# A change to a kernel

A Trainium2 kernel in raw Bass. Each change is traced through the code before it is run; then its result is given, and at the end why.

## The inputs

From the reference program:

~~~python
kernel_name = 'mk_gnn_ffn_d1_gnn_r8_6e23d5'
~~~

The reference program's inputs, by name, type and shape:

~~~text
x: float32 [6250, 256]
src: int32 [100000]
dst: int32 [100000]
edge_attr_256: float32 [100000, 256]
L0_gnn_W1: float32 [512, 256]
L0_gnn_b1: float32 [256]
L0_gnn_W2: float32 [256, 256]
L0_gnn_b2: float32 [256]
L0_gnn_W3: float32 [256, 256]
L0_gnn_b3: float32 [256]
L0_ffn_W_fx: float32 [256, 512]
L0_ffn_b_fx: float32 [512]
L0_ffn_W_x: float32 [256, 512]
L0_ffn_b_x: float32 [512]
L0_ffn_W_slice: float32 [64, 64]
L0_ffn_b_slice: float32 [64]
L0_ffn_W_q: float32 [64, 64]
L0_ffn_W_k: float32 [64, 64]
L0_ffn_W_v: float32 [64, 64]
L0_ffn_W_out: float32 [512, 256]
L0_ffn_b_out: float32 [256]
L0_ffn_temperature: float32 [1, 8, 1, 1]
~~~

## The kernel

This version passes the check below. Parts that the changes do not touch are left out, as marked.

~~~python
from contextlib import ExitStack
import concourse.bass as bass
from concourse import mybir
F32 = mybir.dt.float32
BF16 = mybir.dt.bfloat16
I32 = mybir.dt.int32
U16 = mybir.dt.uint16
ALU = mybir.AluOpType
ACT = mybir.ActivationFunctionType
AX = mybir.AxisListType
P = 128
UNROLL = 4
WINDOW = 64
ROWS_PER_PART = 2
GROUP = P * ROWS_PER_PART
CHUNK_GROUPS = 4
CHUNK_PAIRS = CHUNK_GROUPS // 2
# ... lines 18 to 23 stand in the diff
WHOLE = 40
PAIRED = 84
def past(t, n):
    return not isinstance(t, int) or t >= n
def before(t, n):
    return not isinstance(t, int) or t < n
def sums_ahead(c, groups):
    if isinstance(c, int):
# ... lines 32 to 57 left out
def build(nc, x, dst, edges, w1, b1, w2, b2, w3, b3, w_fx, b_fx, w_x, b_x, w_slice, b_slice,
          w_q, w_k, w_v, w_out, b_out, temperature, out):
    N, F = x.shape
    E = edges.shape[0]
    KF = F // P
    H = temperature.shape[1]
    D, G = w_slice.shape
    S = H * G
    PAIRS = S // P
    TILES = -(-N // P)
# ... lines 68 to 73 left out
    CHUNK_EDGES = CHUNK_GROUPS * GROUP
# ... lines 75 to 84 left out
    SCALE = float(D) ** -0.5
    assert F == KF * P and P == 2 * G and D == G and S == 512 and AGG >= N + WINDOW
    assert LAST_EDGES % ROWS_PER_PART == 0 and 2 * EDGE_TRIPS == TILES - 1
    MLP_CHUNKS = (TILES - 1) // 4
    with ExitStack() as ctx:
        def sb(name, shape, dt=F32):
            return ctx.enter_context(nc.sbuf_tensor(name, shape, dt))
        def sem(name):
            return ctx.enter_context(nc.semaphore(name))
        x_sb = sb("x_sb", [P, TILES, F])
        big = sb("big", [P, KF * AGG + KF * NPAD])
        agg = big[:, 0:KF * AGG].rearrange("p (h n) -> p h n", h=KF)
        h1x = big[:, KF * AGG:].rearrange("p (h n) -> p h n", h=KF)
        sw_t = big[:, 0:PAIRS * NPAD].bitcast(U16).rearrange("p (t h n) -> p t h n", t=TILES, h=2)
# ... lines 99 to 101 left out
        ring_mem = sb("ring_mem", [P, UNROLL * CHUNK_GROUPS * ROWS_PER_PART * F])
        ring = ring_mem[:, :].rearrange("p (s g k f) -> p s g k f", s=UNROLL, g=CHUNK_GROUPS, k=ROWS_PER_PART)
        ring8 = ring_mem[:, :].rearrange("p (s t f) -> p s t f", s=UNROLL, t=SUBTILES)
        def part(start, size):
            return ring_mem[:, start:start + size]
        h1_t = part(0, 1024).rearrange("p (m n) -> p m n", m=KF)
        h2_t = part(1024, 1024).rearrange("p (m n) -> p m n", m=KF)
# ... lines 109 to 135 stand in the diff
        side = sb("side", [P, 3072])
        hot = side[:, 0:UNROLL * SUBTILES * WINDOW].rearrange("p (b t n) -> p b t n", b=UNROLL, t=SUBTILES)
        win_sb = side[:, 2048:3072].rearrange("p (b n) -> p b n", b=2)
# ... lines 139 to 141 left out
        m_blk = side[:, 2048:3072].rearrange("p (j n) -> p j n", j=PAIRS)
        halves = side[:, 2048:3072].bitcast(U16).rearrange("p (b h n) -> p b h n", b=2, h=2)
        early = side[:, 0:2048].rearrange("p (b n) -> p b n", b=UNROLL)
        w2_sb = part(5376, 512).rearrange("p (k n) -> p k n", k=KF)
        w3_sb = part(5888, 512).rearrange("p (k n) -> p k n", k=KF)
        xn = sb("xn", [P, UNROLL, F])
        xo = xn
        vw = xn[:, :, :]
        ln_t = sb("ln_t", [P, KF, 2 * P])
        w1a_sb = sb("w1a_sb", [P, KF, F])
        wx = [part(4096, 512), part(7424, 512)]
        wx_t = part(6400, 1024).rearrange("p (k j n) -> p k j n", k=KF, j=PAIRS)
        bx_rep = side[:, 2048:2560].rearrange("p (j n) -> p j n", j=PAIRS)
        fold_mem = part(7936, 256)
        blk_s = fold_mem[:, 0:128]
        bx_col = fold_mem[:, 128:132]
        bsl_bc = fold_mem[:, 132:196]
# ... lines 159 to 165 stand in the diff
        base_col = sb("base_col", [P, 7])
        base_one, base_two, base_few = base_col[0:WHOLE, 0:1], base_col[0:PAIRED - WHOLE, 1:3], base_col[0:FEW, 3:7]
        far_col = sb("far_col", [P, 1])
        far_one = sb("far_one", [P, 1])
        zero = sb("zero", [P, 1])
        far_i = sb("far_i", [1, 2], I32)
        b1_sb = sb("b1_sb", [P, KF])
        b2_sb = sb("b2_sb", [P, KF])
        half = sb("half", [P, UNROLL])
        row_no = sb("row_no", [P, 1])
        row_ok = sb("row_ok", [P, 1])
        bn6 = sb("bn6", [P, UNROLL, 6])
        mv1 = sb("mv1", [P, 2, 2])
        var_e = sb("var_e", [P, UNROLL])
        rstd1 = sb("rstd1", [P, 2])
        shift1 = sb("shift1", [P, 2])
        minus = sb("minus", [P, 2])
        mv4 = sb("mv4", [P, UNROLL, 2])
        eps = sb("eps", [P, UNROLL])
        mean2 = sb("mean2", [P, TILES])
        rstd2 = sb("rstd2", [P, TILES])
        carrier = sb("carrier", [P, 1])
        mx = sb("mx", [P, UNROLL, H])
        sm = sb("sm", [P, UNROLL, H])
        rc = sb("rc", [P, UNROLL, H])
        g_iota = side[:, 0:512]
        g_hot = part(2048, 2048).rearrange("p (k n) -> p k n", k=UNROLL)
        g_dst = part(4608, SUBTILES).bitcast(I32)
        g_abs = part(4616, SUBTILES)
        g_cov = part(4624, SUBTILES)
        g_win = part(4632, SUBTILES)
        ps = ctx.enter_context(nc.psum_tensor("ps", [P, 8, 512], F32))
# ... lines 198 to 207 left out
        late_in = sem("late_in")
        dst_clear = sem("dst_clear")
        consts = sem("consts")
# ... lines 211 to 238 left out
        l1_psum = sem("l1_psum")
# ... lines 240 to 250 left out
        fold_v = sem("fold_v")
# ... lines 252 to 256 left out
        biased = sem("biased")
# ... lines 258 to 261 left out
        recip_ready = sem("recip_ready")
        sw_ready = sem("sw_ready")
        xn_used = sem("xn_used")
        split_ready = sem("split_ready")
        turned = [sem(f"turned{b}") for b in range(2)]
        sw_summed = sem("sw_summed")
        att_v = sem("att_v")
        att_a = sem("att_a")
# ... lines 270 to 275 stand in the diff
        y_ready = sem("y_ready")
        y_out = [sem(f"y_out{q}") for q in range(2)]
        block = ctx.enter_context(nc.Block())
# ... lines 279 to 283 left out
        def _(sp):
            def chunk_rows(c, groups):
                rows = edges[bass.ds(c * CHUNK_EDGES, CHUNK_EDGES), :]
                return rows.rearrange("(g p k) f -> p g (k f)", g=groups, p=P) if groups > 1 else rows.rearrange(
# ... lines 288 to 304 left out
            def chunk(c, s, i, groups):
# ... lines 306 to 318 left out
                if isinstance(c, int) and c == 0:
                    rest_of_dst()
                if isinstance(c, int) and c == 3:
# ... lines 322 to 333 left out
            sp.dma_start(w1b_sb, w1[F:2 * F, :].rearrange("(k p) n -> p k n", p=P)).then_inc(w1b_in, 16)
            for k in range(KF):
                sp.dma_start(wx[k], w_x[k * P:(k + 1) * P, :]).then_inc(fold_in, 16)
            sp.dma_start(b3_bc, b3.rearrange("(a n) -> a n", a=1).broadcast_to([P, F])).then_inc(b3_in, 16)
            sp.dma_start(bx_col, b_x.rearrange("(j p) -> p j", p=P), allow_slow_non_contiguous=True).then_inc(fold_in, 16)
            sp.dma_start(bsl_bc, b_slice.rearrange("(a g) -> a g", a=1).broadcast_to([P, G])).then_inc(fold_in, 16)
            sp.dma_start(temp_bc, temperature.rearrange("a h b c -> a (h b c)").broadcast_to([P, H])
                         ).then_inc(fold_in, 16)
            sp.wait_ge(blk_clear, 1)
            for hh in range(2):
                sp.dma_start(blk_s[hh * D:(hh + 1) * D, hh * G:(hh + 1) * G], w_slice).then_inc(fold_in, 16)
# ... lines 345 to 377 left out
                sp.wait_ge(gen_group, CHUNKS + 1)
            sp.wait_ge(win_psum, CHUNKS)
            sp.wait_ge(fold_t, 1)
# ... lines 381 to 393 stand in the diff
                                       halves[:, s % 2].rearrange("p h n -> p (h n)")).then_inc(turned[s % 2], 16)
            run_steps(sp, turn_tile, TILES, 1, MLP_CHUNKS - 1)
            def store(t, s, i):
# ... lines 397 to 400 left out
                elif isinstance(t, int) and t == TILES - 1:
# ... lines 402 to 407 left out
        def _(pool):
            pool.memset(zero[:, :], 0.0).then_inc(agg_clear, 1)
            pool.memset(dst_few[0:FEW, TAIL_GROUPS * GROUP:CHUNK_EDGES], 0).then_inc(dst_clear, 1)
            pool.memset(ident[:, :], 0.0).then_inc(consts, 1)
            pool.wait_ge(consts, 1)
            pool.affine_select(out=ident[:, :], in_=ident[:, :], compare_op=ALU.not_equal, fill=1.0, base=0,
                               pattern=[[-1, P]], channel_multiplier=1).then_inc(consts, 1)
            pool.iota(iota_w[:, :], [[1, WINDOW]], base=0, channel_multiplier=0,
                      allow_small_or_imprecise_dtypes=True).then_inc(consts, 1)
# ... lines 417 to 429 stand in the diff
                pool.wait_ge(step_sem, count)
                pool.tensor_tensor(dest, var_e[:, 0:n], half[:, 0:n], ALU.pow).then_inc(done, 1)
            def ln_pair(i, n):
# ... lines 433 to 435 left out
                pool.tensor_tensor(var_e[:, 0:n], mv1[:, 0:n, 1], eps[:, 0:n], ALU.add)
                pool.tensor_tensor(shift1[:, 0:n], mv1[:, 0:n, 0], minus[:, 0:n], ALU.mult).then_inc(var1_ready, 1)
# ... lines 438 to 440 left out
                pool.tensor_tensor(shift1[:, 0:n], shift1[:, 0:n], rstd1[:, 0:n], ALU.mult).then_inc(rstd1_ready, 1)
# ... lines 442 to 449 left out
            def add_b3(i, n):
                pool.tensor_tensor(tiles_of(i * 4, n), tiles_of(i * 4, n),
                                   b3_bc.unsqueeze(1).broadcast_to([P, n, F]), ALU.add).then_inc(xb3_ready, 1)
            def rstd_chunk(i, n):
                rstd(mv4[:, 0:n, 1], rstd2[:, bass.ds(i * 4, n)], n, mv2_ready, i * 4 + n, var2_ready,
# ... lines 455 to 460 stand in the diff
                pool.wait_ge(rstd2_ready, i)
                rstd_chunk(i, 4)
            add_b3(MLP_CHUNKS, 1)
# ... lines 464 to 466 left out
            pool.memset(sw_sum, 0.0).then_inc(sw_summed, 1)
            def soft_step(t, s, i):
                if before(t, TILES):
                    pool.wait_ge(max_ready, t + 1)
                    v = soft[:, s, :].rearrange("p (h g) -> p h g", h=H)
                    pool.tensor_tensor(v, v, mx[:, s, :].unsqueeze(2).broadcast_to([P, H, G]),
                                       ALU.subtract).then_inc(shifted, 1)
# ... lines 474 to 479 stand in the diff
                    pool.tensor_tensor(sw_sum, sw_sum, soft[:, (s - 1) % UNROLL, :], ALU.add).then_inc(sw_summed, 1)
            run_steps(pool, soft_step, TILES + 1, 1, (TILES - 1) // UNROLL - 1)
# ... lines 482 to 491 stand in the diff
                pool.tensor_tensor(xo[:, s, :], x_sb[:, bass.ds(t, 1), :].rearrange("p a f -> p (a f)"),
                                   bout_bc, ALU.add).then_inc(xo_ready, 1)
            run_steps(pool, residual, TILES, 1, MLP_CHUNKS - 1)
        @block.scalar
        def _(act):
            act.dma_start(w1a_sb[:, :, :], w1[0:F, :].rearrange("(k p) n -> p k n", p=P)).then_inc(mlp_in, 16)
            act.dma_start(b1_sb[:, :], b1.rearrange("(m p) -> p m", p=P), allow_slow_non_contiguous=True).then_inc(mlp_in, 16)
            act.dma_start(b2_sb[:, :], b2.rearrange("(m p) -> p m", p=P), allow_slow_non_contiguous=True).then_inc(mlp_in, 16)
            act.wait_ge(agg_clear, 1)
            act.activation(big[:, 0:CLEAR_A], zero[:, 0:1].broadcast_to([P, CLEAR_A]), ACT.Copy).then_inc(agg_clear, 1)
            act.wait_ge(mlp_in, 16 * 3)
            def norm_rows(i, n):
                act.wait_ge(rstd1_ready, i + 1)
                for a in range(n):
                    act.activation(xn[:, a, :], x_sb[:, bass.ds(i * 2 + a, 1), :].rearrange("p a f -> p (a f)"),
                                   ACT.Identity, bias=shift1[:, a:a + 1], scale=rstd1[:, a:a + 1]).then_inc(xn1_ready, 1)
            def copy_ln_t(i, n, bank):
                act.wait_ge(ln_tp, i + 1)
                act.activation(ln_t[:, :, 0:n * P], ps[:, bank, :].rearrange("p (k c) -> p k c", k=KF)[:, :, 0:n * P],
                               ACT.Copy).then_inc(ln_t_ready, 1)
            def copy_h1x(i, n, m, bank):
                act.wait_ge(h1x_psum, i * 2 + (m + 1))
                act.activation(h1x[:, m, bass.ds(i * 2 * P, n * P)], ps[:, bank, m * 256:m * 256 + n * P],
                               ACT.Identity, bias=b1_sb[:, m:m + 1]).then_inc(h1x_ready, 1)
            def evacuate(c, s, i, groups):
                cols = groups // 2 * F
                act.wait_ge(win_psum, c + 1)
                act.activation(win_sb[:, s % 2, 0:cols], ps[:, SUM_BANKS[s % 2], 0:cols], ACT.Copy).then_inc(win_ready, 1)
                if past(c, UNROLL):
                    if s == 0:
                        norm_rows(i - 1, 2)
                    elif s == 1:
                        copy_ln_t(i - 1, 2, 4)
                    elif s == 3:
# ... lines 526 to 532 left out
            for k in range(KF):
                act.activation(wx_t[:, k].rearrange("p j n -> p (j n)"), ps[:, k, :], ACT.Copy).then_inc(wx_ready, 1)
# ... lines 535 to 537 left out
            def relus(i, cols, halves):
                act.wait_ge(h1_sum, i + 1)
                act.activation(h1_t[:, :, 0:cols], h1_t[:, :, 0:cols], ACT.Relu).then_inc(h1_ready, 1)
                act.wait_ge(l2_psum, i + 1)
                for m in range(KF):
                    act.activation(h2_t[:, m, 0:cols], halves[m], ACT.Relu,
# ... lines 544 to 546 left out
            def copy_xn_t(t, b):
                act.wait_ge(tp_ready, t + 1)
                act.activation(xn_t[:, b], ps[:, 2 + b, 0:2 * P].rearrange("p (k n) -> p k n", k=KF),
                               ACT.Copy).then_inc(xn_t_ready, 1)
            def soft_step(t, s, i):
                if past(t, 2):
                    act.wait_ge(sw_ready, t - 1)
                    if past(t, 4):
                        act.wait_ge(turned[s % 2], (i * 2 + s // 2 - 1) * 16)
                    act.activation(halves[:, s % 2], words(soft[:, (s - 2) % UNROLL, :]), ACT.Copy).then_inc(split_ready, 1)
# ... lines 557 to 560 left out
                if before(t, TILES):
                    act.wait_ge(shifted, t + 1)
                    act.activation(soft[:, s, :], soft[:, s, :], ACT.Exp).then_inc(exp_ready, 1)
            copy_xn_t(0, 0)
            relus(MLP_CHUNKS, P, [ps[:, 3, m * P:(m + 1) * P] for m in range(KF)])
            run_steps(act, soft_step, TILES + 2, 2, (TILES - 1) // UNROLL - 2)
            def merge_early(t):
# ... lines 568 to 590 stand in the diff
                if past(t, 2 * UNROLL):
# ... lines 592 to 598 stand in the diff
            done = [0]
            def then(ins):
# ... lines 601 to 603 left out
            def one_hot(c, b):
                where = rel[:, bass.ds(c, 1), :].rearrange("p c t -> p (c t)")
                shape = [P, SUBTILES, WINDOW]
                dve.tensor_tensor(hot[:, b], iota_w[:, :].unsqueeze(1).broadcast_to(shape),
                                  where.unsqueeze(2).broadcast_to(shape), ALU.is_equal).then_inc(hot_ready, 1)
            def relative(rows, base, ids, to):
                n = base.shape[1]
                of = ids[0:rows, :].rearrange("c (g e) -> c g e", g=n)
                dve.wait_ge(prep_v, then(dve.tensor_reduce(base, of, AX.X, ALU.min)))
                dve.wait_ge(prep_v, then(dve.tensor_scalar(base, base, 0.0, float(N), ALU.max, ALU.min)))
                for g in range(n):
                    made = then(dve.tensor_scalar(to[0:rows, :].rearrange("c (g e) -> c g e", g=n)[:, g, :], of[:, g, :],
                                                  base[:, g:g + 1], None, ALU.subtract))
                return made
            def into_table(c0, n, bank):
                return then(dve.tensor_copy(rel[:, c0:c0 + n, :],
                                            ps[:, bank, 0:SUBTILES * n].rearrange("p (t c) -> p c t", c=n)))
            dve.wait_ge(dst0_in, 16)
            relative(WHOLE, base_one, dst_one, rel_one)
            dve.wait_ge(prep_t, 1)
# ... lines 624 to 630 stand in the diff
            dve.wait_ge(dst_in, 16 * 4)
            relative(PAIRED - WHOLE, base_two, dst_two, rel_two)
# ... lines 633 to 635 left out
            def rest_of_table():
# ... lines 637 to 645 left out
                then(dve.tensor_reduce(far_one[:, :], rel[:, :, :].rearrange("p c t -> p (c t)"), AX.X, ALU.max))
            far_reg = []
            def far_flag():
                dve.wait_ge(prep_t, 3)
                dve.wait_ge(prep_v, then(dve.tensor_reduce(far_col[0:1, 0:1], ps[0:1, 5, 0:P], AX.X, ALU.max)))
# ... lines 651 to 663 left out
            def chunk(c, s, i, groups):
                if isinstance(c, int) and c == UNROLL:
# ... lines 666 to 669 left out
                if s == 0:
                    n_regs = min(UNROLL, CHUNKS - c) * groups if isinstance(c, int) else UNROLL * groups
                    dve.load(base_regs[0:n_regs], base_i[0:1, bass.ds(sums_ahead(c, groups), n_regs)])
                    for n, r in enumerate(base_regs[0:n_regs]):
                        base_of[n] = dve.snap(r, min_val=0, max_val=N)
                for g in range(groups if before(c, FULL_CHUNKS) else TAIL_GROUPS):
                    dve.wait_ge(groups_added, sums_ahead(c, groups) + (CREDIT + g))
                    win = agg[:, :, bass.ds(base_of[s * groups + g], WINDOW)]
                    pair = ps[:, TURN_BANKS[s], (g // 2) * F:(g // 2 + 1) * F].rearrange("p (h n) -> p h n", h=KF)
                    dve.tensor_tensor(win, win, pair[:, :, (g % 2) * WINDOW:(g % 2 + 1) * WINDOW],
                                      ALU.add).then_inc(groups_added, 1)
                if isinstance(c, int) and c == UNROLL + 1:
# ... lines 682 to 689 left out
                if isinstance(c, int) and c == FULL_CHUNKS - 2:
# ... lines 691 to 695 left out
            with dve.If(far_reg[0] > 0):
                dve.wait_ge(groups_added, CREDIT + ALL_SUMS)
                dve.wait_ge(fold_t, 1)
                for n in range(512 // WINDOW):
                    dve.tensor_scalar(g_iota[:, n * WINDOW:(n + 1) * WINDOW], iota_w[:, :], float(n * WINDOW), None,
                                      ALU.add).then_inc(gen_v, 1)
# ... lines 702 to 704 left out
                def far_chunk(c, steps):
# ... lines 706 to 708 left out
                    dve.tensor_scalar(g_cov, rel[:, bass.ds(c, 1), :].rearrange("p c t -> p (c t)"),
                                      float(WINDOW), float(4 * AGG), ALU.is_lt, ALU.mult).then_inc(gen_v, 1)
                    dve.wait_ge(gen_v, ahead + 2)
                    dve.tensor_tensor(g_abs, g_abs, g_cov, ALU.add).then_inc(gen_v, 1)
                    for half_of, tiles in enumerate(steps):
                        for w in range(WIDES):
                            turn = half_of * WIDES + w
                            dve.wait_ge(gen_v, ahead + (3 + turn))
                            dve.tensor_scalar(g_win, g_abs, float(w * WIDE), None, ALU.subtract).then_inc(gen_v, 1)
# ... lines 718 to 723 left out
                            last = dve.tensor_tensor(view, view, ps[:, 0:2, 0:WIDE], ALU.add)
# ... lines 725 to 730 left out
            def add_h1(i, cols, bank=0):
                dve.wait_ge(l1_psum, i + 1)
                dve.tensor_tensor(h1_t[:, :, 0:cols], ps[:, bank:bank + 2, 0:cols], h1x[:, :, bass.ds(i * 4 * P, cols)],
                                  ALU.add).then_inc(h1_sum, 1)
            def residual(i, n):
                if past(i, 1):
                    dve.wait_ge(var2_ready, i)
                dve.wait_ge(xb3_ready, i + 1)
                dve.wait_ge(l3_psum, i + 1)
# ... lines 740 to 746 stand in the diff
                                 ).then_inc(bn2_done, 1)
                dve.wait_ge(bn2_done, i * 4 + n)
# ... lines 749 to 753 left out
            def heads(v):
                return v.rearrange("p (h g) -> p h g", h=H)
            folded = [0]
            def fold_step(ins):
                ins.then_inc(fold_v, 1)
# ... lines 759 to 761 left out
            dve.wait_ge(fold_v, fold_step(dve.tensor_scalar(inv_temp, temp_bc, 0.1, 5.0, ALU.max, ALU.min)))
            fold_step(dve.reciprocal(inv_temp, inv_temp))
            fold_step(dve.tensor_copy(bx_rep, bx_col.unsqueeze(2).broadcast_to([P, PAIRS, P])))
            inv_all = inv_temp.unsqueeze(2).broadcast_to([P, H, G])
            dve.wait_ge(h1x_ready, 2 * EDGE_TRIPS)
            add_h1(0, 4 * P, bank=2)
# ... lines 768 to 770 left out
            for k in range(KF):
                fold_step(dve.tensor_tensor(heads(wc[:, k, :]), heads(ps[:, 6 + k, :]), inv_all, ALU.mult))
# ... lines 773 to 775 left out
            dve.wait_ge(fold_v, fold_step(dve.tensor_tensor(heads(c_bc), heads(ps[:, 6, :]),
                                                            bsl_bc.unsqueeze(1).broadcast_to([P, H, G]), ALU.add)))
            fold_step(dve.tensor_tensor(heads(c_bc), heads(c_bc), inv_all, ALU.mult))
# ... lines 779 to 784 left out
            def normalise(t, s):
                if past(t, UNROLL):
                    dve.wait_ge(xn_used, t - UNROLL + 1)
                dve.tensor_scalar(xn[:, s, :], x_sb[:, bass.ds(t, 1), :].rearrange("p a f -> p (a f)"),
                                  mean2[:, bass.ds(t, 1)], rstd2[:, bass.ds(t, 1)], ALU.subtract, ALU.mult
                                  ).then_inc(xn2_ready, 1)
            def soft_step(t, s, i):
                if isinstance(t, int) and t == 1:
                    residual(MLP_CHUNKS, 1)
                if isinstance(t, int) and t == 3:
# ... lines 795 to 797 left out
                if before(t, TILES):
                    dve.wait_ge(logits_ready, t + 1)
                    if past(t, UNROLL):
                        dve.wait_ge(split_ready, t - UNROLL + 1)
                        dve.wait_ge(xn_used, t - UNROLL + 1)
                        dve.wait_ge(sw_summed, t - UNROLL + 2)
                    dve.tensor_tensor(soft[:, s, :], ps[:, s % 2, :], c_bc, ALU.add).then_inc(biased, 1)
                    dve.wait_ge(biased, t + 1)
                    dve.tensor_reduce(mx[:, s, :], heads(soft[:, s, :]), AX.X, ALU.max).then_inc(max_ready, 1)
                if past(t, 1):
                    r = (s - 1) % UNROLL
                    dve.wait_ge(exp_ready, t)
                    dve.tensor_reduce(sm[:, r, :], heads(soft[:, r, :]), AX.X, ALU.add).then_inc(total_ready, 1)
# ... lines 811 to 821 stand in the diff
            normalise(1, 1)
            residual(MLP_CHUNKS - 1, 4)
            dve.wait_ge(fold_v, 7)
            run_steps(dve, soft_step, TILES + 1, 1, (TILES - 1) // UNROLL - 1)
            n_att = [0]
            def att_step(ins):
# ... lines 828 to 883 stand in the diff
                if past(t, UNROLL):
                    dve.wait_ge(y_out[s // 2], i * 16)
                dve.tensor_tensor(o_sb[:, s, :], ps[:, s, 0:F], xo[:, s, :], ALU.add).then_inc(y_ready, 1)
            run_steps(dve, finish, TILES, 1, MLP_CHUNKS - 1)
        @block.tensor
# ... lines 889 to 895 stand in the diff
                       rhs=ident[:, :].unsqueeze(1).broadcast_to([P, blocks, P]), start=True, stop=True)
            def into_columns(rows, groups, of, bank):
                by_tile = of[0:rows, :].rearrange("c (g p k) -> c g k p", g=groups, p=P)
                for t in range(SUBTILES):
                    per = SUBTILES // groups
                    last = tr(ps[:, bank, t * rows:(t + 1) * rows], by_tile[:, t // per, t % per, :],
                              ident[0:rows, 0:rows])
                return last
            def base_row(rows, base, bank, col):
                for g in range(base.shape[1]):
                    tr(ps[0:1, bank, col + g * rows:col + (g + 1) * rows], base[:, g:g + 1], ident[0:rows, 0:rows])
# ... lines 907 to 912 left out
            def far_row():
                tr(ps[0:1, 5, 0:P], far_one[:, 0:1], ident[:, :]).then_inc(prep_t, 1)
            keep_busy(2, 4, 3)
# ... lines 916 to 919 left out
            def window_sums(c, s, i, groups):
# ... lines 921 to 924 left out
                for pair in range(groups // 2):
                    for k in range(per):
                        for side_of in range(2):
# ... lines 928 to 932 left out
                            last = mm(ps[side_of * WINDOW:(side_of + 1) * WINDOW, SUM_BANKS[s % 2],
                                         pair * F:(pair + 1) * F],
# ... lines 935 to 937 left out
            def turn(c, s, groups):
# ... lines 939 to 941 left out
                for pair in range(groups // 2):
                    for h in range(KF):
                        cols = slice(pair * F + h * P, pair * F + (h + 1) * P)
                        last = tr(ps[:, TURN_BANKS[s], cols], win_sb[:, s % 2, cols], ident[:, :])
# ... lines 946 to 1016 left out
            def layer1(i, cols, bank=0):
# ... lines 1018 to 1021 left out
                last.then_inc(l1_psum, 1)
            def layer2(i, cols, halves):
                pe.wait_ge(h1_ready, i + 1)
                for m in range(KF):
                    for k in range(KF):
                        last = mm(halves[m], lhsT=w2_sb[:, k, m * P:(m + 1) * P],
                                  rhs=h1_t[:, k, 0:cols], start=(k == 0), stop=(k == KF - 1))
                last.then_inc(l2_psum, 1)
            def layer3(i, n):
# ... lines 1031 to 1033 left out
                for a in range(n):
                    for k in range(KF):
                        last = mm(ps[:, 4 + a // 2, (a % 2) * F:(a % 2 + 1) * F],
# ... lines 1037 to 1041 left out
            layer1(0, 4 * P, bank=2)
            for m in range(KF):
                first_layer_x(EDGE_TRIPS, 1, m, bank=5 + m)
# ... lines 1045 to 1049 left out
            for j in range(PAIRS):
                for k in range(KF):
                    last = mm(ps[:, 6 + k, j * P:(j + 1) * P], lhsT=wx_t[:, k, j, :], rhs=blk_s, start=True, stop=True)
# ... lines 1053 to 1056 left out
            pe.wait_ge(fold_v, 5)
            for j in range(PAIRS):
                last = mm(ps[:, 6, j * P:(j + 1) * P], lhsT=bx_rep[:, j, :], rhs=blk_s, start=True, stop=True)
# ... lines 1060 to 1068 left out
            def tp_rows(t, s):
                pe.wait_ge(xn2_ready, t + 1)
                for k in range(KF):
                    last = tr(ps[:, 2 + s % 2, k * P:(k + 1) * P], xn[:, s, k * P:(k + 1) * P], ident[:, :])
# ... lines 1073 to 1084 stand in the diff
                        pe.wait_ge(biased, t - 1)
                    for k in range(KF):
# ... lines 1087 to 1092 stand in the diff
                    tp_rows(t + 1, (s + 1) % UNROLL)
            tp_rows(0, 0)
# ... lines 1095 to 1152 stand in the diff
                last.then_inc(y_psum, 1)
            run_steps(pe, project, TILES, 1, MLP_CHUNKS - 1)
# ... lines 1155 to 1168 left out
~~~

## The check

Each version is built for the chip and then run in the instruction-level simulator with its race detector on. The run must end, and the outputs must be finite and agree with the reference within bounds. A version can fail by a data race, a semaphore race, a deadlock, NaN or inf, wrong values, a read of memory that it has not written, or a refusal by the build. The simulator fills memory that was never written with NaN and refuses most reads of bytes that still belong to an earlier tile. The race detector takes semaphore waits and drains, with what follows from them, as order. Queue order serves between TensorE's matmuls and transposes, except in the row-tile case below; on another engine it does not order a compute instruction's write after an earlier compute instruction's read, whatever the distance. It also counts as data races, when nothing orders them, two engines on one PSUM bank and 32-partition quadrant, reads included; two matmuls from different row tiles of one tiling mode into one bank and quadrant; and two Pool instructions in which different Q7 cores both read or both write the same 16 partitions, the cores being counted from each operand's start partition. A wait on an engine's compute instruction covers its earlier compute instructions. Most reads of SBUF or PSUM bytes last written under another tensor's name are refused, padding included.

## Change 1, to the kernel above

~~~diff
--- before.py
+++ after.py
@@ -18,6 +18,7 @@
 SUBTILES = CHUNK_GROUPS * ROWS_PER_PART
 SUM_BANKS = (0, 1)
 TURN_BANKS = (2, 3, 6, 7)
+M_BANKS = (4, 6, 5, 7)
 EPS_LN = 1e-5
 EPS_NORM = 1e-5
 CREDIT = 16
@@ -109,27 +110,24 @@
         wfx_sb = part(2048, 1024).rearrange("p (k n) -> p k n", k=KF)
         wout_sb = part(3072, 1024).rearrange("p (j n) -> p j n", j=PAIRS)
         bout_bc = part(4096, 256)
-        bfx_bc = part(4352, 256).rearrange("p (j c) -> p j c", j=PAIRS)
-        wq_sb = part(4608, 64)
-        wk_sb = part(4672, 64)
-        wv2_sb = part(4736, 128)
+        wqkv = part(4352, 384).rearrange("p (w n) -> p w n", w=3)
+        bfx_col = part(4736, 4)
         sw_sum = part(4864, 512)
         soft = part(5376, 2048).rearrange("p (b n) -> p b n", b=UNROLL)
         xn_t = part(7424, 512).rearrange("p (b k n) -> p b k n", b=2, k=KF)
         b3_bc = sw_sum[:, 0:F]
         s_t = part(0, 1024).rearrange("p (k n) -> p k n", k=KF)
-        tok = part(1024, 256).rearrange("p (j c) -> p j c", j=PAIRS)
-        nb = part(1280, 256).rearrange("p (j c) -> p j c", j=PAIRS)
-        norm = part(7936, 4)
-        rnorm = part(7940, 4)
-        att_mx = part(7944, 8)
-        att_sm = part(7952, 8)
-        att_rc = part(7960, 4)
-        tok_t = part(1536, 512)
-        q_t = part(5376, 512)
-        k_t = part(5888, 512)
+        den = part(1024, 256)
+        raw = part(1280, 256)
+        tok = part(1536, 256)
+        k_t = part(1792, 256)
+        ones = part(7936, P // 2)
+        att_mx = part(8000, 4)
+        att_sm = part(8004, 4)
+        att_rc = part(8008, 4)
+        q_blk = part(5888, 512).rearrange("p (j n) -> p j n", j=PAIRS)
         v_blk = part(6400, 512).rearrange("p (j n) -> p j n", j=PAIRS)
-        att = part(6912, 512)
+        att = part(6912, 256)
         a_blk = part(7424, 512).rearrange("p (j n) -> p j n", j=PAIRS)
         stage = soft
         o_sb = h1_t.rearrange("p m n -> p (m n)").rearrange("p (b f) -> p b f", b=UNROLL)
@@ -159,7 +157,6 @@
         temp_bc = fold_mem[:, 196:204]
         inv_temp = fold_mem[:, 204:212]
         ident = sb("ident", [P, P])
-        ones = sb("ones", [P, 1])
         iota_w = sb("iota_w", [P, WINDOW])
         rel = sb("rel", [P, CHUNKS, SUBTILES])
         base_i = xn[:, 2:4, :].rearrange("p b f -> p (b f)").bitcast(I32)
@@ -270,6 +267,8 @@
         att_t = sem("att_t")
         att_p = sem("att_p")
         att_clear = sem("att_clear")
+        late_clear = sem("late_clear")
+        s_half = sem("s_half")
         staged = sem("staged")
         xo_ready = sem("xo_ready")
         y_psum = sem("y_psum")
@@ -381,13 +380,11 @@
             sp.dma_start(wfx_sb, w_fx.rearrange("(k p) n -> p k n", p=P)).then_inc(late_in, 16)
             sp.dma_start(wout_sb, w_out.rearrange("(j p) n -> p j n", p=P)).then_inc(late_in, 16)
             sp.dma_start(bout_bc, b_out.rearrange("(a n) -> a n", a=1).broadcast_to([P, F])).then_inc(late_in, 16)
-            bfx = b_fx.rearrange("(j h c) -> h j c", h=2, c=D)
-            for hh in range(2):
-                sp.dma_start(bfx_bc[hh * G:(hh + 1) * G], bfx[hh:hh + 1].broadcast_to([G, PAIRS, D])
-                             ).then_inc(late_in, 16)
-                sp.dma_start(wv2_sb[0:D, hh * D:(hh + 1) * D], w_v).then_inc(late_in, 16)
-            sp.dma_start(wq_sb[0:D, :], w_q).then_inc(late_in, 16)
-            sp.dma_start(wk_sb[0:D, :], w_k).then_inc(late_in, 16)
+            sp.dma_start(bfx_col, b_fx.rearrange("(j p) -> p j", p=P), allow_slow_non_contiguous=True).then_inc(late_in, 16)
+            sp.wait_ge(late_clear, 1)
+            for n, w in enumerate((w_q, w_k, w_v)):
+                for hh in range(2):
+                    sp.dma_start(wqkv[hh * D:(hh + 1) * D, n, hh * D:(hh + 1) * D], w).then_inc(late_in, 16)
             def turn_tile(t, s, i):
                 sp.wait_ge(split_ready, t + 1)
                 sp.dma_start_transpose(sw_t[:, bass.ds(t, 1), :, :].rearrange("p t h (j n) -> p (t h j) n", n=P),
@@ -417,13 +414,12 @@
             pool.memset(minus[:, :], -1.0)
             pool.memset(half[:, :], -0.5).then_inc(consts, 1)
             pool.memset(eps[:, :], EPS_LN).then_inc(consts, 1)
-            pool.memset(ones[:, :], 1.0).then_inc(consts, 1)
             pool.iota(row_no[:, :], [[0, 1]], base=0, channel_multiplier=1,
                       allow_small_or_imprecise_dtypes=True).then_inc(consts, 1)
             pool.memset(x_sb[:, TILES - 1, :], 0.0).then_inc(x_clear, 1)
             pool.wait_ge(hot_ready, 1)
             pool.memset(big[:, CLEAR_A:KF * AGG], 0.0).then_inc(agg_clear, 1)
-            pool.wait_ge(consts, 7)
+            pool.wait_ge(consts, 6)
             def rstd(mv, dest, n, ready, tiles_ready, step_sem, done, count):
                 pool.wait_ge(ready, tiles_ready)
                 pool.tensor_tensor(var_e[:, 0:n], mv, eps[:, 0:n], ALU.add).then_inc(step_sem, 1)
@@ -455,6 +451,8 @@
                      rstd2_ready, i + 1)
             add_b3(0, 4)
             add_b3(1, 4)
+            pool.wait_ge(l1_psum, 1)
+            pool.memset(wqkv, 0.0).then_inc(late_clear, 1)
             rstd_chunk(0, 4)
             with pool.Fori(1, MLP_CHUNKS - 1) as i:
                 add_b3(i + 1, 4)
@@ -474,6 +472,8 @@
                 if isinstance(t, int) and t == 0:
                     pool.wait_ge(rstd2_ready, MLP_CHUNKS)
                     rstd_chunk(MLP_CHUNKS, 1)
+                    pool.wait_ge(fold_v, 7)
+                    pool.memset(ones, 1.0).then_inc(att_clear, 1)
                 if past(t, 1) and before(t, TILES + 1):
                     pool.wait_ge(sw_ready, t)
                     pool.wait_ge(sw_summed, t)
@@ -482,10 +482,10 @@
             pool.wait_ge(xn_used, TILES)
             pool.wait_ge(split_ready, TILES)
             pool.wait_ge(sw_summed, TILES + 1)
-            pool.memset(v_blk, 0.0).then_inc(att_clear, 1)
-            pool.memset(a_blk, 0.0).then_inc(att_clear, 1)
-            pool.wait_ge(late_in, 16 * 9)
-            pool.wait_ge(att_t, 8)
+            for blk in (q_blk, v_blk, a_blk):
+                pool.memset(blk, 0.0).then_inc(att_clear, 1)
+            pool.wait_ge(late_in, 16 * 10)
+            pool.wait_ge(att_t, 11)
             def residual(t, s, i):
                 if past(t, UNROLL):
                     pool.wait_ge(y_ready, t - UNROLL + 1)
@@ -568,23 +568,34 @@
                 act.activation(words(early[:, t, :]), sw_t[:, t], ACT.Copy).then_inc(staged, 1)
             act.wait_ge(xn_used, TILES)
             act.activation(s_t[:, 1, :], ps[:, 5, :], ACT.Copy).then_inc(att_a, 1)
+            act.wait_ge(biased, TILES)
+            for b in range(2):
+                act.wait_ge(turned[b], 16 * 2)
+            merge_early(0)
+            merge_early(1)
+            act.wait_ge(att_clear, 4)
+            act.wait_ge(att_p, 1)
+            act.activation(q_blk[0:D, :, 0:G], ps[0:D, 0, 0:PAIRS * G].rearrange("p (j g) -> p j g", j=PAIRS),
+                           ACT.Copy, scale=SCALE).then_inc(att_a, 1)
+            act.wait_ge(att_p, 3)
+            for hh in range(2):
+                act.activation(v_blk[hh * D:(hh + 1) * D, :, hh * G:(hh + 1) * G],
+                               ps[hh * D:(hh + 1) * D, 7, 0:PAIRS * G].rearrange("p (j g) -> p j g", j=PAIRS),
+                               ACT.Copy).then_inc(att_a, 1)
+            act.wait_ge(att_v, 11)
+            act.activation(att, att, ACT.Exp).then_inc(att_a, 1)
+            for b in range(2):
+                act.wait_ge(att_t, 5 + b)
+                act.activation(vw[:, 2 * b:2 * b + 2, :], ps[:, 4 + b, :].rearrange("p (j f) -> p j f", f=F),
+                               ACT.Copy).then_inc(att_a, 1)
             for b in range(2):
                 act.wait_ge(turned[b], 16 * ((TILES + 1 - b) // 2))
-            act.wait_ge(biased, TILES)
-            merge_early(0)
-            merge_early(1)
-            act.wait_ge(att_clear, 2)
-            act.wait_ge(att_p, 1)
-            act.activation(q_t[0:D, :], ps[0:D, 0, :], ACT.Copy, scale=SCALE).then_inc(att_a, 1)
+            act.wait_ge(att_v, 15)
+            for j in (1, 3):
+                act.wait_ge(att_t, 8 + j)
+                act.activation(m_blk[:, j, :], ps[:, M_BANKS[j], 0:F], ACT.Copy, scale=att_rc[:, j:j + 1]).then_inc(att_a, 1)
             merge_early(2)
             merge_early(3)
-            act.wait_ge(att_v, 13)
-            act.activation(att[0:G, :], att[0:G, :], ACT.Exp).then_inc(att_a, 1)
-            act.wait_ge(att_t, 5)
-            act.activation(vw, ps[:, 4:6, :].rearrange("p b (j f) -> p (b j) f", f=F), ACT.Copy).then_inc(att_a, 1)
-            act.wait_ge(att_t, 6)
-            act.activation(a_blk[G:2 * G, :, G:2 * G], ps[G:2 * G, 6, 0:PAIRS * G].rearrange("p (j g) -> p j g", j=PAIRS),
-                           ACT.Copy).then_inc(att_a, 1)
             def stage_step(t, s, i):
                 if not past(t, UNROLL):
                     return
@@ -592,7 +603,7 @@
                     act.wait_ge(y_psum, t - UNROLL + 1)
                 act.activation(words(stage[:, s, :]), sw_t[:, bass.ds(t, 1)].rearrange("p t h n -> p (t h) n"),
                                ACT.Copy).then_inc(staged, 1)
-            act.wait_ge(att_t, 8)
+            act.wait_ge(att_t, 11)
             run_steps(act, stage_step, TILES, 2, MLP_CHUNKS - 2)
         @block.vector
         def _(dve):
@@ -624,7 +635,7 @@
             dve.wait_ge(prep_v, into_table(0, WHOLE, 6))
             for c in range(3):
                 one_hot(c, c)
-            dve.wait_ge(consts, 7)
+            dve.wait_ge(consts, 6)
             dve.tensor_scalar(row_ok[:, :], row_no[:, :], float(LAST_ROWS), None, ALU.is_lt).then_inc(groups_added, CREDIT)
             bases_one = then(dve.tensor_copy(base_i[0:1, 0:2 * WHOLE].rearrange("a (c g) -> a c g", g=2),
                                              ps[0:1, 7, 0:WHOLE].unsqueeze(2).broadcast_to([1, WHOLE, 2])))
@@ -740,7 +751,7 @@
                 rows = tiles_of(i * 4, n)
                 dve.tensor_tensor(rows, rows, ps[:, 4:6, :].rearrange("p b (t f) -> p (b t) f", f=F)[:, 0:n, :],
                                   ALU.add).then_inc(x2_ready, 1)
-                dve.wait_ge(consts, 7)
+                dve.wait_ge(consts, 6)
                 dve.wait_ge(x2_ready, i + 1)
                 for a in range(n):
                     dve.bn_stats(bn6[:, a, :], x_sb[:, bass.ds(i * 4 + a, 1), :].rearrange("p a f -> p (a f)")
@@ -811,11 +822,11 @@
                     dve.wait_ge(total_ready, t)
                     dve.reciprocal(rc[:, r, :], sm[:, r, :]).then_inc(recip_ready, 1)
                     dve.wait_ge(recip_ready, t)
+                    out, by = heads(soft[:, r, :]), rc[:, r, :].unsqueeze(2).broadcast_to([P, H, G])
                     if isinstance(t, int) and t == TILES:
-                        dve.tensor_scalar(rc[:, r, :], rc[:, r, :], row_ok[:, 0:1], None, ALU.mult).then_inc(recip_ready, 1)
-                        dve.wait_ge(recip_ready, t + 1)
-                    dve.tensor_tensor(heads(soft[:, r, :]), heads(soft[:, r, :]),
-                                      rc[:, r, :].unsqueeze(2).broadcast_to([P, H, G]), ALU.mult).then_inc(sw_ready, 1)
+                        dve.scalar_tensor_tensor(out, out, row_ok[:, 0:1], by, ALU.mult, ALU.mult).then_inc(sw_ready, 1)
+                    else:
+                        dve.tensor_tensor(out, out, by, ALU.mult).then_inc(sw_ready, 1)
             dve.wait_ge(rstd2_ready, MLP_CHUNKS - 1)
             dve.wait_ge(fold_t, 3)
             normalise(0, 0)
@@ -828,56 +839,48 @@
                 ins.then_inc(att_v, 1)
                 n_att[0] += 1
                 return n_att[0]
-            dve.wait_ge(xn_used, TILES)
+            def by_pair(v):
+                return v.rearrange("p (j g) -> p j g", j=PAIRS)
+            dve.wait_ge(s_half, 1)
             att_step(dve.tensor_copy(s_t[:, 0, :], ps[:, 4, :]))
+            dve.wait_ge(late_in, 16 * 10)
             dve.wait_ge(att_t, 1)
-            dve.wait_ge(late_in, 16 * 9)
-            n = att_step(dve.tensor_copy(norm, ps[:, 0, 0:PAIRS]))
+            att_step(dve.tensor_scalar(den, ps[:, 0, 0:PAIRS * G], EPS_NORM, None, ALU.add))
+            n_raw = att_step(dve.tensor_tensor(by_pair(raw), by_pair(ps[:, 0, 0:PAIRS * G]),
+                                               bfx_col.unsqueeze(2).broadcast_to([P, PAIRS, G]), ALU.mult))
+            dve.wait_ge(att_v, n_raw)
+            att_step(dve.reciprocal(den, den))
+            for k in range(KF):
+                dve.wait_ge(att_t, 2 + k)
+                n = att_step(dve.tensor_tensor(raw, ps[:, 1 + k, 0:PAIRS * G], raw, ALU.add))
+                dve.wait_ge(att_v, n)
+            att_step(dve.tensor_tensor(tok, raw, den, ALU.mult))
+            dve.wait_ge(att_clear, 4)
+            dve.wait_ge(att_p, 1)
+            att_step(dve.tensor_scalar(q_blk[D:P, :, G:P], by_pair(ps[D:P, 0, 0:PAIRS * G]), SCALE, None, ALU.mult))
+            dve.wait_ge(att_p, 2)
+            att_step(dve.tensor_copy(k_t, ps[:, 3, 0:PAIRS * G]))
+            dve.wait_ge(att_t, 4)
+            scores = by_pair(ps[:, 2, 0:PAIRS * G])
+            n = att_step(dve.tensor_reduce(att_mx, scores, AX.X, ALU.max))
             dve.wait_ge(att_v, n)
-            att_step(dve.tensor_scalar(rnorm, norm, EPS_NORM, None, ALU.add))
-            n = att_step(dve.tensor_tensor(nb, bfx_bc, norm.unsqueeze(2).broadcast_to([P, PAIRS, D]), ALU.mult))
+            att_step(dve.tensor_tensor(by_pair(att), scores, att_mx.unsqueeze(2).broadcast_to([P, PAIRS, G]),
+                                       ALU.subtract))
+            dve.wait_ge(att_a, 5)
+            n_sum = att_step(dve.tensor_reduce(att_sm, by_pair(att), AX.X, ALU.add))
+            dve.wait_ge(att_t, 7)
+            turned_att = ps[0:G, 6, :].rearrange("p (j n) -> p j n", j=PAIRS)
+            for hh in (1, 0):
+                att_step(dve.tensor_copy(a_blk[hh * G:(hh + 1) * G, :, hh * G:(hh + 1) * G],
+                                         turned_att[:, :, hh * G:(hh + 1) * G]))
+            dve.wait_ge(att_v, n_sum)
+            n = att_step(dve.reciprocal(att_rc, att_sm))
             dve.wait_ge(att_v, n)
-            n = att_step(dve.reciprocal(rnorm, rnorm))
-            dve.wait_ge(att_t, 2)
-            tp = ps[:, 1, :].rearrange("p (j c) -> p j c", j=PAIRS)
-            for hh in range(2):
-                rows = slice(hh * G, (hh + 1) * G)
-                n = att_step(dve.tensor_tensor(tok[rows], tp[rows, :, hh * D:(hh + 1) * D], nb[rows], ALU.add))
-            dve.wait_ge(att_v, n)
-            att_step(dve.tensor_tensor(tok, tok, rnorm.unsqueeze(2).broadcast_to([P, PAIRS, D]), ALU.mult))
-            dve.wait_ge(att_t, 3)
-            att_step(dve.tensor_copy(tok_t[0:D, :], ps[0:D, 2, :]))
-            dve.wait_ge(att_clear, 2)
-            dve.wait_ge(att_p, 2)
-            att_step(dve.tensor_copy(k_t[0:D, :], ps[0:D, 1, :]))
-            dve.wait_ge(att_p, 3)
-            vp = ps[:, 3, :].rearrange("p (j n) -> p j n", j=PAIRS)
-            for hh in range(2):
-                rows = slice(hh * D, (hh + 1) * D)
-                n_v = att_step(dve.tensor_copy(v_blk[rows, :, hh * G:(hh + 1) * G], vp[rows, :, hh * G:(hh + 1) * G]))
-            dve.wait_ge(att_t, 4)
-            at3 = att[0:G, :].rearrange("p (h g) -> p h g", h=H)
-            sp3 = ps[0:G, 2, :].rearrange("p (h g) -> p h g", h=H)
-            dve.tensor_reduce(att_mx[0:G, :], sp3, AX.X, ALU.max).then_inc(biased, 1)
-            dve.wait_ge(biased, TILES + 1)
-            att_step(dve.tensor_tensor(at3, sp3, att_mx[0:G, :].unsqueeze(2).broadcast_to([G, H, G]), ALU.subtract))
-            dve.wait_ge(att_a, 3)
-            n = att_step(dve.tensor_reduce(att_sm[0:G, :], at3, AX.X, ALU.add))
-            dve.wait_ge(att_v, n)
-            for hh in range(2):
-                att_step(dve.reciprocal(att_rc[hh * G:(hh + 1) * G, :],
-                                        att_sm[0:G, :].rearrange("p (j h) -> p h j", h=2)[:, hh, :]))
-            dve.wait_ge(att_t, 6)
-            att_step(dve.tensor_copy(a_blk[0:G, :, 0:G],
-                                     ps[0:G, 6, 0:PAIRS * G].rearrange("p (j g) -> p j g", j=PAIRS)))
             for b in range(2):
-                dve.wait_ge(att_t, 7 + b)
-                if b == 0:
-                    dve.wait_ge(att_v, 16)
-                    for half_of in range(2):
-                        dve.wait_ge(turned[half_of], 16 * ((TILES + 1 - half_of) // 2))
-                att_step(dve.tensor_tensor(m_blk[:, 2 * b:2 * b + 2, :], ps[:, 4 + b, :].rearrange("p (j f) -> p j f", f=F),
-                                           att_rc[:, 2 * b:2 * b + 2].unsqueeze(2).broadcast_to([P, 2, F]), ALU.mult))
+                dve.wait_ge(turned[b], 16 * ((TILES + 1 - b) // 2))
+            for j in (0, 2):
+                dve.wait_ge(att_t, 8 + j)
+                att_step(dve.tensor_scalar(m_blk[:, j, :], ps[:, M_BANKS[j], 0:F], att_rc[:, j:j + 1], None, ALU.mult))
             def finish(t, s, i):
                 dve.wait_ge(y_psum, t + 1)
                 dve.wait_ge(xo_ready, t + 1)
@@ -889,7 +892,7 @@
         def _(pe):
             mm = nc.tensor.matmul
             tr = nc.tensor.transpose
-            pe.wait_ge(consts, 7)
+            pe.wait_ge(consts, 6)
             def keep_busy(times, blocks, bank):
                 for _ in range(times):
                     mm(ps[:, bank, 0:blocks * P].rearrange("p (a n) -> p a n", n=P), lhsT=ident[:, :],
@@ -1073,12 +1076,18 @@
                 last.then_inc(tp_ready, 1)
             def soft_step(t, s, i):
                 r = (s - 3) % UNROLL
+                def token_sums(k):
+                    last = mm(ps[:, 4 + k, :], lhsT=xn[:, r, k * P:(k + 1) * P], rhs=soft[:, r, :],
+                              start=isinstance(t, int) and t == 3, stop=isinstance(t, int) and t == TILES + 2)
+                    if k == KF - 1:
+                        last.then_inc(xn_used, 1)
+                    elif isinstance(t, int) and t == TILES + 2:
+                        last.then_inc(s_half, 1)
                 if past(t, 3):
                     pe.wait_ge(sw_ready, t - 2)
-                    for k in range(KF):
-                        last = mm(ps[:, 4 + k, :], lhsT=xn[:, r, k * P:(k + 1) * P], rhs=soft[:, r, :],
-                                  start=isinstance(t, int) and t == 3, stop=isinstance(t, int) and t == TILES + 2)
-                    last.then_inc(xn_used, 1)
+                    token_sums(0)
+                    if not (isinstance(t, int) and t == TILES - 1):
+                        token_sums(1)
                 if before(t, TILES):
                     pe.wait_ge(xn_t_ready, t + 1)
                     if past(t, 2):
@@ -1087,6 +1096,8 @@
                         last = mm(ps[:, s % 2, :], lhsT=xn_t[:, s % 2, k, :], rhs=wc[:, k, :],
                                   start=(k == 0), stop=(k == KF - 1))
                     last.then_inc(logits_ready, 1)
+                if isinstance(t, int) and t == TILES - 1:
+                    token_sums(1)
                 if isinstance(t, int) and t == 0:
                     layer3(MLP_CHUNKS, 1)
                 if before(t, TILES - 1):
@@ -1095,58 +1106,58 @@
             layer2(MLP_CHUNKS, P, [ps[:, 3, m * P:(m + 1) * P] for m in range(KF)])
             pe.wait_ge(fold_v, 7)
             run_steps(pe, soft_step, TILES + 3, 2, (TILES - 1) // UNROLL - 2)
+            pe.wait_ge(late_in, 16 * 10)
+            pe.wait_ge(att_clear, 1)
             pe.wait_ge(sw_summed, TILES + 1)
+            by_head = sw_sum.rearrange("p (j h g) -> p h j g", j=PAIRS, h=2)
+            for hh in range(2):
+                last = mm(ps[hh * D:(hh + 1) * D, 0, 0:PAIRS * G].rearrange("p (j g) -> p j g", j=PAIRS),
+                          lhsT=ones, rhs=by_head[:, hh], start=True, stop=True)
+            last.then_inc(att_t, 1)
+            for k in range(KF):
+                if k == 0:
+                    pe.wait_ge(att_v, 1)
+                else:
+                    pe.wait_ge(att_a, 1)
+                for j in range(PAIRS):
+                    for hh in range(2):
+                        cols = slice((2 * j + hh) * G, (2 * j + hh + 1) * G)
+                        last = mm(ps[hh * D:(hh + 1) * D, 1 + k, j * G:(j + 1) * G], lhsT=wfx_sb[:, k, cols],
+                                  rhs=s_t[:, k, cols], start=True, stop=True)
+                last.then_inc(att_t, 1)
+            pe.wait_ge(att_v, 7)
+            for n, bank in enumerate((0, 3, 7)):
+                mm(ps[:, bank, 0:PAIRS * G], lhsT=wqkv[:, n, :], rhs=tok, start=True, stop=True).then_inc(att_p, 1)
+            pe.wait_ge(att_a, 2)
+            pe.wait_ge(att_v, 9)
             for j in range(PAIRS):
-                last = mm(ps[:, 0, j:j + 1], lhsT=sw_sum[:, j * P:(j + 1) * P], rhs=ones[:, 0:1], start=True, stop=True)
+                last = mm(ps[:, 2, j * G:(j + 1) * G], lhsT=q_blk[:, j, :], rhs=k_t[:, j * G:(j + 1) * G],
+                          start=True, stop=True)
             last.then_inc(att_t, 1)
-            pe.wait_ge(att_v, 1)
-            pe.wait_ge(att_a, 1)
-            pe.wait_ge(late_in, 16 * 9)
-            for j in range(PAIRS):
-                for k in range(KF):
-                    last = mm(ps[:, 1, j * P:(j + 1) * P], lhsT=s_t[:, k, j * P:(j + 1) * P],
-                              rhs=wfx_sb[:, k, j * P:(j + 1) * P], start=(k == 0), stop=(k == KF - 1))
-            last.then_inc(att_t, 1)
-            pe.wait_ge(att_v, 8)
-            for j in range(PAIRS):
-                last = tr(ps[0:D, 2, j * P:(j + 1) * P], tok[:, j, :], ident[:, :])
-            last.then_inc(att_t, 1)
-            keep_busy(2, 2, 7)
-            pe.wait_ge(att_v, 9)
-            mm(ps[0:D, 0, :], lhsT=wq_sb[0:D, :], rhs=tok_t[0:D, :], start=True, stop=True).then_inc(att_p, 1)
-            mm(ps[0:D, 1, :], lhsT=wk_sb[0:D, :], rhs=tok_t[0:D, :], start=True, stop=True).then_inc(att_p, 1)
-            mm(ps[:, 3, :], lhsT=wv2_sb[0:D, :], rhs=tok_t[0:D, :], start=True, stop=True).then_inc(att_p, 1)
-            pe.wait_ge(att_a, 2)
-            pe.wait_ge(att_v, 10)
-            for h in range(H):
-                last = mm(ps[0:G, 2, h * G:(h + 1) * G], lhsT=q_t[0:D, h * G:(h + 1) * G],
-                          rhs=k_t[0:D, h * G:(h + 1) * G], start=True, stop=True)
-            last.then_inc(att_t, 1)
-            pe.wait_ge(att_v, 12)
+            pe.wait_ge(att_a, 4)
             for j in range(PAIRS):
                 last = mm(ps[:, 4 + j // 2, (j % 2) * F:(j % 2 + 1) * F], lhsT=v_blk[:, j, :], rhs=wout_sb[:, j, :],
                           start=True, stop=True)
-            last.then_inc(att_t, 1)
-            keep_busy(2, 2, 7)
-            pe.wait_ge(att_a, 3)
-            for j in range(PAIRS):
-                last = tr(ps[:, 6, j * G:(j + 1) * G], att[0:G, j * P:(j + 1) * P], ident[0:G, 0:G])
-            last.then_inc(att_t, 1)
-            keep_busy(1, 2, 7)
-            pe.wait_ge(att_a, 5)
-            pe.wait_ge(att_v, 17)
-            for j in range(PAIRS):
-                last = mm(ps[:, 4 + j // 2, (j % 2) * F:(j % 2 + 1) * F], lhsT=a_blk[:, j, :], rhs=vw[:, j, :],
-                          start=True, stop=True)
                 if j % 2 == 1:
                     last.then_inc(att_t, 1)
+            pe.wait_ge(att_a, 5)
+            for j in range(PAIRS):
+                last = tr(ps[0:G, 6, j * P:(j + 1) * P], att[:, j * G:(j + 1) * G], ident[:, :])
+            last.then_inc(att_t, 1)
+            pe.wait_ge(att_v, 14)
+            for j in range(PAIRS):
+                if j % 2 == 0:
+                    pe.wait_ge(att_a, 6 + j // 2)
+                mm(ps[:, M_BANKS[j], 0:F], lhsT=a_blk[:, j, :], rhs=vw[:, j, :], start=True, stop=True).then_inc(att_t, 1)
             def project(t, s, i):
                 pe.wait_ge(staged, t + 1)
                 if past(t, UNROLL):
                     pe.wait_ge(y_ready, t - UNROLL + 1)
                 for j in range(PAIRS):
                     if isinstance(t, int) and t == 0 and j % 2 == 0:
-                        pe.wait_ge(att_v, 18 + j // 2)
+                        pe.wait_ge(att_v, 16 + j // 2)
+                    if isinstance(t, int) and t == 0 and j % 2 == 1:
+                        pe.wait_ge(att_a, 8 + j // 2)
                     rows = (stage if past(t, UNROLL) else early)[:, s, j * P:(j + 1) * P]
                     last = mm(ps[:, s, 0:F], lhsT=rows, rhs=m_blk[:, j, :],
                               start=(j == 0), stop=(j == PAIRS - 1))
~~~

### Trace

1. Hunks in order.
 - `M_BANKS = (4, 6, 5, 7)` is new.
 - Ring aliases are redrawn: `wqkv` 4352..4736, `bfx_col` 4736..4740, `den` 1024, `raw` 1280, `tok` 1536, `k_t` 1792, `ones` 7936..8000, `att_mx/sm/rc` 8000..8012, `q_blk` 5888, `att` 6912..7168.
 - The `ones` tensor goes. Semaphores `late_clear` and `s_half` are added.
 - SP: late DMAs change and a wait on `late_clear` appears.
 - Pool: `consts` 7 becomes 6; memsets of `wqkv`, `ones`, `q_blk`; `late_in` 160, `att_t` 11.
 - ACT: the attention tail is reordered and two `m_blk` copies are added.
 - DVE: last-tile mask by `scalar_tensor_tensor`; the attention tail is rewritten.
 - PE: `token_sums` is split; norm, wfx, qkv, scores, vw, transposes and M are rewritten; `project` waits change.

2. Is 6 the full `consts` count? Increments are ident memset, affine_select, iota, half, eps, row_no: six. All four printed waits changed. Closed.

3. `late_in`: wfx, wout, bout, bfx_col, plus 3×2 blocks gives 10, so 160 is the full total and no partial DMA count can satisfy it.

4. Who used `wqkv`'s bytes before the memset? `wx[0]` covers 4096..4608, `g_dst`..`g_win` cover 4608..4640, and ring slot 2 held edges. Pool waits `l1_psum` 1, a PE completion that follows the window sums. The w_x transposes and the far branch's last waits are in lines left out. SP waits `fold_t` 1 before overwriting `wx[0]` with `bout_bc`, which fits transposes finished early. No printed line shows a later reader. The DMA blocks follow `sp.wait_ge(late_clear, 1)`, so off-diagonal zeros survive.

5. Can SP's wait deadlock? Pool reaches the memset after `add_b3(0, 4)` and `add_b3(1, 4)`; b3 is loaded earlier on SP. Layer 1 of chunk 0 depends on agg and w1b, whose DMA SP issued earlier. No printed edge leads from `l1_psum` back to SP's later instructions.

6. `ones` lies inside `blk_s`. The last matmul reading `blk_s` fills bank 6; DVE reads that as fold step 6, then makes step 7. `pool.wait_ge(fold_v, 7)` therefore orders the memset after the PE read. `att_mx` at 8000 is also in `blk_s` only; `bsl_bc` begins at 8068. PE waits `att_clear` 1 before reading `ones`. Increments are all Pool's, in order: ones 1, then q, v, a blocks 2, 3, 4.

7. Split token sums. Step t handles tile t-3 and makes `xn_used` t-2. At t=TILES-1 the k=1 half moves behind the logits. DVE's soft step for tile TILES-1 needs `xn_used` TILES-4, given at PE step TILES-2, before the deferred one. The normalise of TILES-1 needs the same value, and `tp_rows(TILES-1)` stands after it in PE step TILES-2. No cycle. At t=3 both halves start, at TILES+2 both stop; banks 4 and 5 have independent bits. At TILES+2 `s_half` fires on the k=0 matmul, so DVE reads bank 4 while PE writes bank 5: different banks. ACT reads bank 5 after `xn_used` TILES.

8. DVE mask: the operand `out` is in place, `row_ok[:, 0:1]` is the scalar, `by` the broadcast reciprocal. All are SBUF and start at partition 0. `recip_ready` is waited to t; the dropped TILES+1 increment had its only wait dropped with it.

9. `att_v` count: 1 s_t[0], 2 den, 3 raw, 4 reciprocal, 5 and 6 bank adds, 7 tok, 8 q upper, 9 k_t, 10 max, 11 subtract, 12 sum, 13 and 14 a_blk, 15 att_rc, 16 and 17 m_blk 0 and 2. PE waits 1, 7, 9, 14, 16, 17; ACT 11 and 15. Each names the right producer. DVE's own reads: wait 3 covers den before its reciprocal; wait 6 covers reciprocal 4 and raw before tok; 10 before the subtract; 15 before m_blk.

10. `att_a`: 1 s_t[1], 2 q lower, 3 and 4 v, 5 exp, 6 and 7 vw, 8 and 9 m_blk 1 and 3. PE's 1, 2, 4, 5, 6+j//2, 8+j//2 match. `att_t`: 1 norm, 2 and 3 wfx, 4 scores, 5 and 6 vw, 7 transposes, 8..11 M. Waits 5+b, 7, 8+j, 11 match. The chain runs q/k, scores, subtract, exp, sum and transpose, a_blk, M without an edge pointing backward.

11. PSUM banks. Bank 0: norm read by DVE (2, 3), overwritten by q after `att_v` 7. ACT then reads partitions 0..63 and DVE 64..127 together. The Trainium skill's PSUM page says different quadrants of a bank may be accessed at once. Bank 2 is read as wfx k=1 (step 6), rewritten after `att_v` 9. Banks 4 and 5 for vw follow `att_v` 1 and `att_a` 1; M rewrites them after `att_a` 6 and 7. Bank 6 M follows `att_v` 14, after both a_blk copies. Bank 7 M follows `att_a` 4. Readers then are DVE on 4 and 5, ACT on 6 and 7. `project` uses banks 0..3, whose readers finished by `att_v` 11.

12. Values. Norm: `ones` is [128,64], so each half's 64 output partitions hold the sum for head 2j+hh, slice g. wfx gives partition (hh,c), column (j,g), matching `bfx_col` p = hh·64+c. Block-diagonal `wqkv` keeps halves apart. Scores come out (hh,g1) by (j,g2), so max and sum over g2 per j are right. Transposed att is g2 by (hh,g1); the copies place it in the diagonal block, hh=1 moving partitions 0..63 to 64..127. The previous `att_rc` reciprocal made the same shift, and an output's start is its own field. M times `att_rc[(hh,g1), j]` is the normalised product.

13. Reused SBUF. `q_blk`, `v_blk`, `att` are in `soft`, `a_blk` in `xn_t`; Pool's memsets wait `xn_used`, `split_ready`, `sw_summed`, and DVE and ACT wait `att_clear` 4. `stage` overwrites after `att_t` 11, with DVE's sum of `att` covered by ACT's `att_v` 15. `den`..`k_t` replace `h2_t`, read by layer 3 earlier in PE order than `s_half`. Pool's xo over `vw` follows `att_t` 11.

14. ACT waits only `turned` 32 before merging tiles 0 and 1. Could mixed DMA increments meet it? Before overwriting `halves[b]`, ACT waits for that buffer's prior transpose in full, so one DMA per semaphore is in flight, and ACT has already observed higher totals. `m_blk`, sharing `halves`, is written on both engines after the full `turned` totals: TILES is odd, (TILES+1-b)//2 each. `staged` order 0..3 is kept.

15. Legality: each DVE tensor_tensor has at most one PSUM input. `ACT.Copy` with a [P,1] `scale` operand is new; the skill's ScalarE page allows scale as a per-partition pointer. 64-column outputs start at partition 0 or 64, legal column tiles.

16. No fault stands. The riskiest new access is Pool's `wqkv` memset over old ring bytes, closed by `pool.wait_ge(l1_psum, 1)` as far as printed lines show; next is the shared bank 0 read, closed by separate quadrants. The forecast is a pass.

Verdict before the run: it passes the check (chance of passing: 83 in 100).

### Result

The version passed the check.

## Why change 1 passed

A near version failed with a data race:

~~~text
PsumBankConflict: PSUM bank conflict (core 0): PE WRITE(ps) and the earlier Activation READ(ps) both use PSUM bank 5, partitions 0-31, and nothing orders them: the earlier instruction is Activation instruction #423 and engine PE is only synchronized with Activation instructions through #422.
Prior Instruction I-1091 : ACT Activation wait:S[att_t]>=6 out=[dt.float32@xn_set+512:[[1024, 128], [1, 512]]] in=[dt.float32@ps_set+2560:[[4096, 128], [1, 512]], 0, 1, 0] func=ActivationFunctionType.Copy  update:S[att_a]++1
[cut]
~~~

From that version to this one:

~~~diff
--- before.py
+++ after.py
@@ -19,4 +19,5 @@
 SUM_BANKS = (0, 1)
 TURN_BANKS = (2, 3, 6, 7)
+M_BANKS = (4, 6, 5, 7)
 EPS_LN = 1e-5
 EPS_NORM = 1e-5
@@ -593,5 +594,5 @@
             for j in (1, 3):
                 act.wait_ge(att_t, 8 + j)
-                act.activation(m_blk[:, j, :], ps[:, 4 + j, 0:F], ACT.Copy, scale=att_rc[:, j:j + 1]).then_inc(att_a, 1)
+                act.activation(m_blk[:, j, :], ps[:, M_BANKS[j], 0:F], ACT.Copy, scale=att_rc[:, j:j + 1]).then_inc(att_a, 1)
             merge_early(2)
             merge_early(3)
@@ -880,5 +881,5 @@
             for j in (0, 2):
                 dve.wait_ge(att_t, 8 + j)
-                att_step(dve.tensor_scalar(m_blk[:, j, :], ps[:, 4 + j, 0:F], att_rc[:, j:j + 1], None, ALU.mult))
+                att_step(dve.tensor_scalar(m_blk[:, j, :], ps[:, M_BANKS[j], 0:F], att_rc[:, j:j + 1], None, ALU.mult))
             def finish(t, s, i):
                 dve.wait_ge(y_psum, t + 1)
@@ -1148,5 +1149,5 @@
                 if j % 2 == 0:
                     pe.wait_ge(att_a, 6 + j // 2)
-                mm(ps[:, 4 + j, 0:F], lhsT=a_blk[:, j, :], rhs=vw[:, j, :], start=True, stop=True).then_inc(att_t, 1)
+                mm(ps[:, M_BANKS[j], 0:F], lhsT=a_blk[:, j, :], rhs=vw[:, j, :], start=True, stop=True).then_inc(att_t, 1)
             def project(t, s, i):
                 pe.wait_ge(staged, t + 1)
~~~

The place most likely to break is the M product rewriting banks 4 and 5 while ACT is still copying vw out of them. The two copies complete as `att_a` 6 (bank 4) and 7 (bank 5). PE waits only at even j, by `pe.wait_ge(att_a, 6 + j // 2)`, so j=1 runs with only 6 known.

`M_BANKS = (4, 6, 5, 7)` fits that. j=0 writes bank 4 after 6; j=1 writes bank 6, whose DVE readers end at `att_v` 14; j=2 writes bank 5 after 7; j=3 writes bank 7, whose v copies ended by `att_a` 4.

The near version wrote `ps[:, 4 + j, 0:F]`, so j=1 hit bank 5 under wait 6. Its message names the bank-5 copy I-1091 (`S[att_t]>=6`) as ACT #423, with PE synchronised only through #422. The PE writer's id is cut; from the code it is likely the j=1 matmul.

The deciding rule, in the message and in the Trainium skill's PSUM page, is that two engines' accesses to one bank and quadrant must be ordered. The page says hardware does not arbitrate. Neither version's chip behaviour was run.

The trace in hindsight. The forecast was right. Step 11 decided it: of "M rewrites them after `att_a` 6 and 7", the near version lacked the 7 for bank 5. "Bank 6 M follows `att_v` 14" held in both versions, and it makes bank 6 safe for j=1. Recounting gives `att_v` 17, `att_a` 9, `att_t` 11 and `late_in` 160, as traced. Step 16 ranked the `wqkv` memset and the shared bank 0 read as riskiest and passed over the `M_BANKS` order. Steps 4 and 5 lean on left-out lines, and step 6 assumes that they hold no further fold step; the pass shows no fault there in the simulator.

To carry over. When one wait serves two successive PSUM writes, list each write's bank against the completion count of that bank's last reader. A wait that covers the first bank's copy does not cover the next one.
